# A change to a kernel

A Trainium2 kernel in raw Bass for eight cores. Each change is traced through the code before it is run; then its result is given, and at the end why.

## The inputs

The reference program's inputs, by name, type and shape, before any split over the cores:

~~~text
x: float32 [16, 512, 384]
adj: float32 [16, 512, 512]
L0_gnn_Wq: float32 [384, 384]
L0_gnn_Wk: float32 [384, 384]
L0_gnn_Wv: float32 [384, 384]
L0_gnn_bv: float32 [384]
L0_gnn_Wo: float32 [384, 384]
L0_gnn_bo: float32 [384]
L1_gnn_Wq: float32 [384, 384]
L1_gnn_bq: float32 [384]
L1_gnn_Wk: float32 [384, 384]
L1_gnn_bk: float32 [384]
L1_gnn_Wv: float32 [384, 384]
L1_gnn_bv: float32 [384]
L1_gnn_beta: float32 []
~~~

## The kernel

This version passes the check below. Parts that the changes do not touch are left out, as marked.

~~~python
from contextlib import ExitStack
from concourse import mybir
F32 = mybir.dt.float32
F32R = mybir.dt.float32r
ALU = mybir.AluOpType
ACT = mybir.ActivationFunctionType
P = 128
CORES = 8
ALL_GRAPHS = 16
B = ALL_GRAPHS // CORES
N, D, H = 512, 384, 12
HD = D // H
GH = P // HD
G = H // GH
C = N // P
HALF = N // 2
BLOCKS = 2 * G
WAVES = G * C
SLOTS_OF_UNIT = GH * WAVES
HELD = 2
RING = 3
WORK = 4
MASKED = -9000000000000000.0
LN_EPS = 1e-5
BIG = 3.0e38
DMA = 16
PIECES = 9
FIRST_PIECES, SECOND_PIECES = 3, 6
ONE = 2
PARTS = {"x": 1, "q": 1, "k": 2, "v": 2, "n": 1, "w": 1, "r": 1}
FREED_AFTER = {"t": 1, "x": 2, "q": 2, "k": 3, "v": 3, "n": 2, "r": 2, "w": 2}
FIRST_STEPS = [("q", 0), ("k", 0), 0, 1, 2, 3]
SCHEDULES = {
# ... lines 34 to 48 left out
        ("k", "next", 0, 32), ("v", "next", 0, 35), ("v", "next", 1, 36), ("v", "next", 2, 39),
        ("q", "next", 1, 39), ("v", "next", 3, 42), ("k", "next", 1, 45)],
    (1, 1): [
        ("n", "post", 0, 7), ("n", "post", 1, 8), ("n", "post", 2, 9), ("n", "post", 3, 11),
        ("q", "own", 2, 14), ("k", "own", 2, 16), ("n", "own", 0, 46), ("n", "own", 1, 46)],
}
ON_DVE = {
    (0, 0): (2, 5, 7, 14, 20, 23, 27, 29, 35, 36, 42, 43),
    (0, 1): (2, 3, 13, 16, 21, 25, 28, 31, 32, 39, 46),
    (1, 0): (1, 3, 6, 7, 10, 12, 17, 22, 27, 28, 31, 32, 38, 39, 44, 45),
    (1, 1): (4, 7, 14, 17, 22, 26, 30, 31, 33, 35, 36, 39, 40, 43, 44, 45),
}
SPLIT_ATTENDED = (12, 13, 14)
BIAS_SLOTS = (36, 40, 44, 47)
NORM_SLOT = (21, 14)
NORMED_SLOT = (23, 24)
WEIGH_AT = (4, 4, 4, 4)
O_COPY_AT = 6
UNITS = tuple(ON_DVE)
class Unit:
    def __init__(self, layer, graph):
        self.layer, self.graph = layer, graph
    def before(self):
        return Unit(self.layer, self.graph - 1) if self.graph or not self.layer else Unit(0, B - 1)
LAST = Unit(1, B - 1)
class Signal:
    def __init__(self, sem, layer0=1, layer1=None):
        self.sem = sem
        self.per = (layer0, layer0 if layer1 is None else layer1)
    def at(self, unit, count):
        return unit.graph * self.per[unit.layer] + unit.layer * B * self.per[0] + count
    def begun(self, unit, count):
        return self.at(unit, count) > 0
def is_last(unit):
    return unit.layer == LAST.layer and unit.graph == LAST.graph
def place(t):
    wave, h = t // GH, t % GH
    block = wave // 2
    return block, block // 2, block % 2, wave % 2, h
def two_layer_graph_attention(nc, x, x_turned, adj, wq0, wk0, wv0, bv0, wo0, bo0,
                              wq1, bq1, wk1, bk1, wv1, bv1, beta, out):
    with ExitStack() as ctx:
        def sb(name, shape, dt=F32):
            return ctx.enter_context(nc.sbuf_tensor(name, [P] + shape, dt))
        def signal(name, layer0=1, layer1=None):
            return Signal(ctx.enter_context(nc.semaphore(name)), layer0, layer1)
# ... lines 95 to 115 left out
        xT_lo = sb("xT_lo", [G, N], F32R)
        attT_hi, attT_lo = xT_hi, xT_lo
        qk = sb("qk", [2, 4, N], F32R)
        v_sb = sb("v_sb", [G, C, P])
        minus_s = sb("minus_s", [HELD, GH, N])
        probs = minus_s
        probsT = sb("probsT", [2, GH, C, HALF])
        minus_max = sb("minus_max", [RING, 2, GH])
        sums = sb("sums", [RING, 2, GH])
        live_row = sb("live_row", [C, H])
        rinv = sb("rinv", [C, H])
        oT = sb("oT", [G, N])
        stats = sb("stats", [C, 6])
# ... lines 129 to 131 left out
        ps_s = ctx.enter_context(nc.psum_tensor("ps_s", [P, GH, N], F32))
        ps_work = ctx.enter_context(nc.psum_tensor("ps_work", [P, WORK, N], F32))
# ... lines 134 to 139 left out
        w_pool_hi, w_pool_out = signal("w_pool_hi"), signal("w_pool_out")
# ... lines 141 to 143 left out
        xT_next_hi = signal("xT_next_hi")
        xin_loaded = [signal(f"xin_loaded{i}") for i in range(B)]
        raw_loaded = signal("raw_loaded", 2 * DMA)
        scored = signal("scored", SLOTS_OF_UNIT)
        maxed = signal("maxed", SLOTS_OF_UNIT)
        expd = signal("expd", SLOTS_OF_UNIT)
        turned = signal("turned", SLOTS_OF_UNIT)
        turned_out_act, turned_out_dve = signal("turned_out_act"), signal("turned_out_dve")
        o_ready, o_out = signal("o_ready", BLOCKS), signal("o_out", BLOCKS)
        inverting = signal("inverting", 3 * BLOCKS, 0)
        inverted = signal("inverted", BLOCKS)
        spread_out = signal("spread_out", G, 0)
        bias_masked = signal("bias_masked", 0, C)
        bias_out = signal("bias_out", C)
# ... lines 158 to 173 left out
        def nodes(t, unit):
            return t[unit.graph].rearrange("(c p) d -> p c d", p=P)
        def features(t):
            return t.rearrange("(t p) n -> p t n", p=P)
        def wide(tile):
            return tile.rearrange("p (t n) -> p t n", t=G)
        first_raw = probsT[:].rearrange("p b h c q -> p (b h c q)")
        xT_raw = wide(first_raw[:, 0:G * N])
        v_raw = wide(first_raw[:, G * N:G * N + G * D])
        xT_next_raw = wide(scratch[:].rearrange("p c d -> p (c d)"))
        q_raw = wide(x_rows[:, 1].rearrange("p c d -> p (c d)")[:, 0:G * D])
        k_raw = wide(oT[:].rearrange("p g n -> p (g n)")[:, 0:G * D])
        one, rest, every = slice(0, P), slice(P, D), slice(0, D)
# ... lines 187 to 191 left out
        def parts_of(i):
            _, m, columns, landed, factor = pieces[i]
            hi, lo = (wo_hi[:], wo_lo[:]) if m is None else (w_hi[:, m], w_lo[:, m])
            return hi[:, :, columns], lo[:, :, columns], landed[:, :, columns], factor
# ... lines 196 to 200 left out
        def jobs_in(slot, own, post, nxt):
            whose_unit = {"own": own, "post": post, "next": nxt}
            return [(kind, whose_unit[whose], i, slot - start)
                    for kind, whose, i, start in SCHEDULES[own.layer, own.graph] if start <= slot < start + PARTS[kind]]
        def jobs_done(slot, own, post, nxt):
            return [(kind, unit, i) for kind, unit, i, part in jobs_in(slot, own, post, nxt)
                    if part == PARTS[kind] - 1]
        def first_steps():
            return [step if step in range(GH) else (step[0], Unit(0, 0), step[1]) for step in FIRST_STEPS]
        def last_jobs():
            return [("n", LAST, i) for i in range(C // 2, C)]
        def qk_parts(unit, g):
            halves = qk[:, (G * (B * unit.layer + unit.graph) + g) % 2]
            return {"q": (halves[:, 0], halves[:, 1]), "k": (halves[:, 2], halves[:, 3])}
        def two_groups_before(unit, g):
            return (unit, g - 2) if g >= 2 else (unit.before(), G + g - 2)
        def weighed_at(slot, own, post):
            if slot > 2 * GH:
                return own, slot // (2 * GH) - 1
            return None if post is None else (post, BLOCKS - 1)
        def key(kind, unit, i):
            return kind, unit.layer, unit.graph, i
        def seats():
            taken, until, holder = {}, [0] * WORK, [None] * WORK
            def take(kind, unit, i, freed):
                seat = min(range(WORK), key=lambda n: until[n])
                taken[key(kind, unit, i)] = seat, holder[seat]
                until[seat], holder[seat] = freed, (kind, unit, i)
            for n, step in enumerate(first_steps()):
                if not isinstance(step, int):
                    take(*step, n - 100)
            slots_before = [0]
            def unit(own, post, nxt):
                for slot in range(SLOTS_OF_UNIT):
                    now = slots_before[0] + slot
                    take("t", own, slot, now + FREED_AFTER["t"])
                    weighed = weighed_at(slot, own, post)
                    if slot % (2 * GH) == WEIGH_AT[0] and weighed is not None:
                        take("o", *weighed, now - WEIGH_AT[0] + O_COPY_AT + 0.9)
                    for kind, its_unit, i, part in jobs_in(slot, own, post, nxt):
                        if part == 0:
                            take(kind, its_unit, i, now + FREED_AFTER[kind])
                slots_before[0] += SLOTS_OF_UNIT
            units(unit)
            take("o", LAST, BLOCKS - 1, slots_before[0] + 1)
            for n, (kind, its_unit, i) in enumerate(last_jobs()):
                take(kind, its_unit, i, slots_before[0] + 2 + n)
            return taken
        def coming(slot, own, nxt):
            unit, t = (own, slot + GH) if slot + GH < SLOTS_OF_UNIT else (nxt, slot + GH - SLOTS_OF_UNIT)
            return None if unit is None else (unit, t)
        def copied_by_dve(unit, slot):
            return slot in ON_DVE[unit.layer, unit.graph]
        def turned_out(unit, t):
            place_in_order = UNITS.index((unit.layer, unit.graph))
            if t < 0:
                place_in_order, t = place_in_order - 1, t + SLOTS_OF_UNIT
            if place_in_order < 0:
                return None
            on_dve = [slot in ON_DVE[u] for u in UNITS[:place_in_order + 1] for slot in range(SLOTS_OF_UNIT)]
            on_dve = on_dve[:place_in_order * SLOTS_OF_UNIT + t + 1]
            return (turned_out_dve.sem, sum(on_dve)) if on_dve[-1] else (turned_out_act.sem, on_dve.count(False))
        seat_of = seats()
        def seat(kind, unit, i):
            return ps_work[:, seat_of[key(kind, unit, i)][0]]
        def seat_left(kind, unit, i):
            before = seat_of[key(kind, unit, i)][1]
            if before is None:
                return None
            kind, unit, i = before
            if kind == "t":
                return turned_out(unit, i)
            done = o_out if kind == "o" else job_out[kind]
            return done.sem, done.at(unit, i + 1)
        block = ctx.enter_context(nc.Block())
        @block.sync
        def _(sp):
            def load_weight(i):
                source, _, columns, landed, _ = pieces[i]
                sp.dma_start(landed[:, :, columns], features(source)[:, :, columns]).then_inc(w_loaded[i].sem, DMA)
            def load_raw_weight(i):
                if i > SECOND_PIECES:
                    sp.wait_ge(w_pool_out.sem, i - FIRST_PIECES)
                load_weight(i)
            def load_adj(unit, half):
                if bias_out.begun(unit, 2 * half):
                    sp.wait_ge(bias_out.sem, bias_out.at(unit, 2 * half))
                sp.dma_start(adj_raw, nodes(adj, unit)[:, 2 * half:2 * half + 2, :]).then_inc(raw_loaded.sem, DMA)
            def load_xin(graph):
                sp.dma_start(x_rows[:, graph], nodes(x, Unit(0, graph))).then_inc(xin_loaded[graph].sem, DMA)
            def store(unit):
                for c in range(C):
                    sp.wait_ge(normed.sem, normed.at(unit, c + 1))
                    sp.dma_start(out[unit.graph, P * c:P * c + P], x_rows[:, unit.graph, c]).then_inc(stored.sem, DMA)
            def unit(own, post, nxt):
                starting = post is None
                switching = nxt is not None and nxt.layer != own.layer
                if switching:
                    sp.wait_ge(bias_out.sem, bias_out.at(own, C))
                    load_raw_weight(6)
                if starting:
                    sp.wait_ge(w_pool_out.sem, 1)
                    sp.wait_ge(first_lo_out.sem, 1)
                    load_weight(5)
                    sp.wait_ge(v_placed.sem, v_placed.at(own, G))
                    sp.dma_start(xT_next_raw, features(x_turned[1])).then_inc(xT_next_loaded.sem, DMA)
                if switching:
                    load_raw_weight(7)
                elif nxt is not None:
                    load_adj(nxt, 0)
                if starting:
                    sp.wait_ge(w_pool_out.sem, 3)
                    load_xin(1)
                if switching:
                    load_raw_weight(8)
                if post is not None and post.layer:
                    store(post)
                if nxt is not None:
                    if switching:
                        sp.wait_ge(w_pool_out.sem, 6)
                        load_adj(nxt, 0)
                    load_adj(nxt, 1)
            first = Unit(0, 0)
            load_weight(0)
            load_weight(1)
            for t in range(G):
                sp.dma_start(xT_raw[:, t], x_turned[0, P * t:P * t + P]).then_inc(xT_loaded[t].sem, DMA)
            load_adj(first, 0)
            for i in (2, 3, 4):
                load_weight(i)
            sp.dma_start(bv_row[:, 0, :], bv0.partition_broadcast(P)).then_inc(setup_loaded.sem, DMA)
            sp.dma_start(bv_row[:, 1, :], bv1.partition_broadcast(P)).then_inc(setup_loaded.sem, DMA)
            sp.dma_start(bo_row[:], bo0.partition_broadcast(P)).then_inc(setup_loaded.sem, DMA)
            sp.dma_start(beta_col[:], beta.partition_broadcast(P)).then_inc(setup_loaded.sem, DMA)
            sp.dma_start(bq_col[:], bq1.rearrange("(g p) -> p g", p=P),
                         allow_slow_non_contiguous=True).then_inc(setup_loaded.sem, DMA)
            sp.dma_start(bk_col[:], bk1.rearrange("(g p) -> p g", p=P),
                         allow_slow_non_contiguous=True).then_inc(setup_loaded.sem, DMA)
            load_adj(first, 1)
            load_xin(0)
            units(unit)
            store(LAST)
            sp.wait_ge(stored.sem, B * C * DMA)
        @block.gpsimd
        def _(pool):
            def factors(which, columns):
                return factor_col[:, which, None, None].to_broadcast([P, G, columns])
            def split_weight(i):
                hi, lo, landed, factor = parts_of(i)
                n = i - FIRST_PIECES
                pool.wait_ge(w_loaded[i].sem, DMA)
                if i >= SECOND_PIECES:
                    read_by = job_ready["vqk"[i - SECOND_PIECES]]
# ... lines 354 to 383 left out
            def att_lo_part(unit, g):
                pool.wait_ge(att_hi_out.sem, att_hi_out.at(unit, g + 1))
                pool.tensor_tensor(attT_lo[:, g, :], oT[:, g, :], attT_hi[:, g, :].bitcast(F32),
                                   ALU.subtract).then_inc(att_lo_out.sem, 1)
# ... lines 388 to 417 left out
            def unit(own, post, nxt):
                switching = nxt is not None and nxt.layer != own.layer
                if post is None:
                    for c in range(2, C):
                        make_bias(own, c)
                    for g in range(2):
                        place_values(own, g)
                place_values(own, 2)
                if post is None:
                    split_weight(5)
                    add_output_bias(own)
                    split_next_x(own)
                elif post.layer == 0:
                    pool.wait_ge(v_placed.sem, v_placed.at(own, G))
                    for g in range(G):
                        spread_inverse(post, g)
                    if switching:
                        split_weight(6)
                    for g in range(G):
                        att_lo_part(post, g)
                    if switching:
                        split_weight(7)
                else:
                    add_residual(post, range(C))
                if post is not None:
                    invert_deviation(post, 1, slice(0, C))
                if switching:
                    pool.wait_ge(normed.sem, normed.at(post, C))
                    split_weight(8)
                    add_output_bias(own)
                if nxt is not None:
                    for c in range(C):
                        make_bias(nxt, c)
                    place_values(nxt, 0)
                    place_values(nxt, 1)
# ... lines 453 to 470 left out
        def _(pe):
# ... lines 472 to 478 left out
            def cols(tile, *at):
                lead, (a, b) = at[:-1], at[-1]
                return lambda t: tile[(slice(None), *lead, t, slice(a, b))]
# ... lines 482 to 493 left out
            def job(kind, unit, i, part, ps_job):
                of = PARTS[kind]
                w, xT = (w_hi, w_lo), (xT_hi, xT_lo)
                if kind == "x":
                    if i == 0:
                        pe.wait_ge(normed.sem, normed.at(Unit(0, unit.graph), C))
                    for c in range(C):
                        mm = pe.transpose(ps_job[:, P * c:P * c + P], x_rows[:, unit.graph, c, P * i:P * i + P],
                                          ident[:])
                elif kind in "qk":
                    m = "qk".index(kind)
                    if kind == "q" and i == unit.layer == unit.graph == 0:
                        mm = first_query_product(ps_job)
                    else:
                        pe.wait_ge(job_out["x"].sem, job_out["x"].at(unit, G))
                        if unit.layer or i:
                            pe.wait_ge(w_pool_out.sem, 5 + m if unit.layer else 1 + m)
                        else:
                            pe.wait_ge(first_lo_out.sem, 1 + m)
                        mm = products(ps_job, [cols(t, m, (P * i, P * i + P)) for t in w],
                                      [cols(t, (0, N)) for t in xT], part, of)
                elif kind == "v":
                    if i == 0 and part == 0:
                        pe.wait_ge(job_out["x"].sem, job_out["x"].at(unit, G))
                        weights_split, count = (w_pool_out, 4) if unit.layer else (first_lo_out, 3)
                        pe.wait_ge(weights_split.sem, count)
                    mm = products(ps_job[:, 0:D], [cols(t, (P * i, P * i + P)) for t in xT],
                                  [cols(t, 2, (0, D)) for t in w], part, of)
                elif kind == "n":
                    if i % 2 == 0:
                        pe.wait_ge(o_out.sem, o_out.at(unit, BLOCKS - 1 + i // 2))
                    for g in range(G):
                        mm = pe.transpose(ps_job[:, P * g:P * g + P], oT[:, g, P * i:P * i + P], ident[:])
                elif kind == "r":
                    pe.wait_ge(spread_out.sem, spread_out.at(unit, i + 1))
                    for c in range(C):
                        mm = pe.transpose(ps_job[:, P * c:P * c + P], spread[:, i, P * c:P * c + P], ident[:])
                elif kind == "w":
                    if i == 0:
                        pe.wait_ge(w_pool_out.sem, 3)
                        pe.wait_ge(att_lo_out.sem, att_lo_out.at(unit, G))
                    mm = products(ps_job[:, 0:D], [cols(t, (P * i, P * i + P)) for t in (attT_hi, attT_lo)],
                                  [cols(t, (0, D)) for t in (wo_hi, wo_lo)], part, of)
                if part == of - 1:
                    mm.then_inc(job_ready[kind].sem, 1)
            def wait_for_seat(kind, unit, i):
                left = seat_left(kind, unit, i)
                if left is not None:
                    pe.wait_ge(*left)
# ... lines 543 to 546 left out
            def score(unit, wave):
                g, c = wave // C, wave % C
                if c == 0:
                    pe.wait_ge(job_out["q"].sem, job_out["q"].at(unit, g + 1))
                    pe.wait_ge(job_out["k"].sem, job_out["k"].at(unit, g + 1))
                parts = qk_parts(unit, g)
                for term, (i, j) in enumerate(((0, 0), (1, 0), (0, 1))):
                    for h in range(GH):
                        t, rows = GH * wave + h, slice(HD * h, HD * h + HD)
                        if term == 0 and maxed.begun(unit, t - GH + 1):
                            pe.wait_ge(maxed.sem, maxed.at(unit, t - GH + 1))
                        mm = pe.matmul(ps_s[:, h, :], parts["q"][i][rows, P * c:P * c + P], parts["k"][j][rows],
                                       start=(term == 0), stop=(term == 2), tile_position=(HD * h, 0))
                        if term == 2:
                            mm.then_inc(scored.sem, 1)
            def turn(unit, t):
                wait_for_seat("t", unit, t)
                pe.wait_ge(expd.sem, expd.at(unit, t + 1))
                to = seat("t", unit, t)
                for kc in range(C):
                    mm = pe.transpose(to[:, P * kc:P * kc + P], probs[:, t // GH % HELD, t % GH, P * kc:P * kc + P],
                                      ident[:])
                mm.then_inc(turned.sem, 1)
            def weigh_values(unit, b, kc):
                g, half = b // 2, b % 2
                if half == 0 and kc == 0:
                    pe.wait_ge(v_placed.sem, v_placed.at(unit, g + 1))
                if kc == 0:
                    end = 2 * GH * (b + 1)
                    for t in {copied_by_dve(unit, t): t for t in range(end - 2 * GH, end)}.values():
                        pe.wait_ge(*turned_out(unit, t))
                    wait_for_seat("o", unit, b)
                to = seat("o", unit, b)
                for h in range(GH):
                    mm = pe.matmul(to[HD * h:HD * h + HD, HALF * half:HALF * half + HALF],
                                   v_sb[:, g, kc, HD * h:HD * h + HD], probsT[:, b % 2, h, kc, :],
                                   start=(kc == 0), stop=(kc == C - 1))
                if kc == C - 1:
                    mm.then_inc(o_ready.sem, 1)
            def unit(own, post, nxt):
                for slot in range(SLOTS_OF_UNIT):
                    scoring = coming(slot, own, nxt)
                    if scoring is not None and slot % GH == 0:
                        score(scoring[0], scoring[1] // GH)
                    turn(own, slot)
                    weighed = weighed_at(slot, own, post)
                    if weighed is not None:
                        for kc in [kc for kc, at in enumerate(WEIGH_AT) if at == slot % (2 * GH)]:
                            weigh_values(*weighed, kc)
                    for todo in jobs_in(slot, own, post, nxt):
                        side_job(*todo)
# ... lines 598 to 610 left out
        def _(act):
            def split_weight(i):
                hi, _, landed, factor = parts_of(i)
                act.wait_ge(w_loaded[i].sem, DMA)
                act.activation(hi, landed, ACT.Copy, scale=factor).then_inc(first_hi_out.sem, 1)
            def job(kind, unit, i):
                if kind not in "xqkv":
                    return
                ps_job = seat(kind, unit, i)
                act.wait_ge(job_ready[kind].sem, job_ready[kind].at(unit, i + 1))
                if kind == "v":
                    if i == 0 and v_placed.begun(unit, 0):
                        act.wait_ge(v_placed.sem, v_placed.at(unit, 0))
                        post = unit.before().before()
                        if post.layer:
                            act.wait_ge(summed.sem, summed.at(post, C))
                        elif post.graph >= 0:
                            act.wait_ge(job_ready["r"].sem, job_ready["r"].at(post, G))
                    act.activation(v_new[:, i, :], ps_job[:, 0:D], ACT.Copy).then_inc(job_out["v"].sem, 1)
                    return
                if kind == "x":
                    act.activation(xT_hi[:, i, :], ps_job, ACT.Copy).then_inc(job_hi[kind].sem, 1)
                    return
                covered_unit, covered = two_groups_before(unit, i)
                if scored.begun(covered_unit, GH * C * (covered + 1)):
                    act.wait_ge(scored.sem, scored.at(covered_unit, GH * C * (covered + 1)))
                hi = qk_parts(unit, i)[kind][0]
                if unit.layer:
                    col = (bq_col if kind == "q" else bk_col)[:, i:i + 1]
                    done = act.activation(hi, ps_job, ACT.Identity, bias=col)
                else:
                    done = act.activation(hi, ps_job, ACT.Copy)
                done.then_inc(job_hi[kind].sem, 1)
            def att_hi_part(unit, own, g):
                act.wait_ge(job_ready["k"].sem, job_ready["k"].at(own, G))
                act.wait_ge(job_out["r"].sem, job_out["r"].at(unit, g + 1))
                act.activation(attT_hi[:, g, :], oT[:, g, :], ACT.Copy).then_inc(att_hi_out.sem, 1)
            def exponentials(unit, t):
                b, _, _, c, h = place(t)
                if t % (2 * GH) == 0:
                    if inverted.begun(unit, b - RING + 1):
                        act.wait_ge(inverted.sem, inverted.at(unit, b - RING + 1))
                act.wait_ge(maxed.sem, maxed.at(unit, t + 1))
                act.activation(probs[:, t // GH % HELD, h, :], minus_s[:, t // GH % HELD, h, :], ACT.Exp,
                               bias=minus_max[:, b % RING, c, h:h + 1], scale=-1.0,
                               accum_out=sums[:, b % RING, c, h:h + 1]).then_inc(expd.sem, 1)
            def turned_copy(unit, t):
                b, _, _, c, h = place(t)
                if o_ready.begun(unit, b - 1):
                    act.wait_ge(o_ready.sem, o_ready.at(unit, b - 1))
                act.wait_ge(turned.sem, turned.at(unit, t + 1))
                act.activation(probsT[:, b % 2, h, :, P * c:P * c + P], seat("t", unit, t).rearrange("p (c q) -> p c q", c=C),
                               ACT.Copy).then_inc(turned_out_act.sem, 1)
            def o_copy(unit, b):
                g, half = b // 2, b % 2
                before = unit.before()
                act.wait_ge(o_ready.sem, o_ready.at(unit, b + 1))
                if before.layer and g == 0:
                    act.wait_ge(job_ready["n"].sem, job_ready["n"].at(before, 2 * half + 2))
                elif not before.layer and half == 0 and att_lo_out.begun(before, g + 1):
                    act.wait_ge(att_lo_out.sem, att_lo_out.at(before, g + 1))
                cols = slice(HALF * half, HALF * half + HALF)
                act.activation(oT[:, g, cols], seat("o", unit, b)[:, cols], ACT.Copy).then_inc(o_out.sem, 1)
            def unit(own, post, nxt):
                for slot in range(SLOTS_OF_UNIT):
                    if slot:
                        for todo in jobs_done(slot - 1, own, post, nxt):
                            job(*todo)
                    if post is not None and post.layer == 0 and slot in SPLIT_ATTENDED:
                        att_hi_part(post, own, SPLIT_ATTENDED.index(slot))
                    if slot % (2 * GH) == O_COPY_AT:
                        if slot > 2 * GH:
                            o_copy(own, slot // (2 * GH) - 1)
                        elif post is not None:
                            o_copy(post, BLOCKS - 1)
                    if not copied_by_dve(own, slot):
                        turned_copy(own, slot)
                    scoring = coming(slot, own, nxt)
                    if scoring is not None:
                        exponentials(*scoring)
            split_weight(0)
            split_weight(1)
            for t in range(G):
                act.wait_ge(xT_loaded[t].sem, DMA)
                act.activation(xT_hi[:, t, :], xT_raw[:, t, :], ACT.Copy).then_inc(xT_first_hi.sem, 1)
            split_weight(2)
            for step in first_steps():
                if isinstance(step, int):
                    exponentials(Unit(0, 0), step)
                else:
                    job(*step)
            act.wait_ge(first_lo_out.sem, 3)
            act.wait_ge(w_pool_out.sem, 2)
            act.wait_ge(setup_scaled.sem, 1)
            units(unit)
            o_copy(LAST, BLOCKS - 1)
        @block.vector
        def _(dve):
            def carry_wait():
                dve.sem_inc(waits_carried.sem, 1)
# ... lines 711 to 715 left out
            def finish_bias(unit, c):
                dve.wait_ge(bias_masked.sem, bias_masked.at(unit, c + 1))
                dve.scalar_tensor_tensor(bias[:, c, :], adj_raw[:, c % 2, :], beta_col[:, 0:1], bias[:, c, :], ALU.mult,
                                         ALU.add).then_inc(bias_out.sem, 1)
            def maxima(unit, t):
                b, g, half, c, h = place(t)
                if h == 0 and g == 0:
                    dve.wait_ge(bias_out.sem, bias_out.at(unit, 2 * half + c + 1))
                dve.wait_ge(scored.sem, scored.at(unit, t + 1))
                carry_wait()
                dve.tensor_tensor_reduce(minus_s[:, t // GH % HELD, h, :], ps_s[:, h, :],
                                         bias[:, 2 * half + c, :], -1.0, BIG, ALU.add, ALU.min,
                                         minus_max[:, b % RING, c, h:h + 1]).then_inc(maxed.sem, 1)
            def invert(unit, b):
                g, half = b // 2, b % 2
                at = (slice(None), slice(2 * half, 2 * half + 2), slice(GH * g, GH * g + GH))
                dve.wait_ge(expd.sem, expd.at(unit, 2 * GH * (b + 1)))
                before = unit.before()
                if b == 0 and not before.layer and before.graph >= 0:
                    dve.wait_ge(spread_out.sem, spread_out.at(before, G))
                s, m = sums[:, b % RING], minus_max[:, b % RING]
                if unit.layer:
                    dve.reciprocal(rinv[at], s).then_inc(inverted.sem, 1)
                    return
                dve.reciprocal(rinv[at], s).then_inc(inverting.sem, 1)
                dve.tensor_scalar(live_row[at], s, float(N), None, ALU.is_equal).then_inc(inverting.sem, 1)
                dve.wait_ge(inverting.sem, inverting.at(unit, 3 * b + 2))
                dve.scalar_tensor_tensor(live_row[at], m, 0.0, live_row[at], ALU.is_equal,
                                         ALU.mult).then_inc(inverting.sem, 1)
                dve.wait_ge(inverting.sem, inverting.at(unit, 3 * b + 3))
                dve.tensor_scalar(live_row[at], live_row[at], -1.0, 1.0, ALU.mult, ALU.add)\
                    .then_inc(inverted.sem, 1)
            def turned_copy(unit, t):
                b, _, _, c, h = place(t)
                if o_ready.begun(unit, b - 1):
                    dve.wait_ge(o_ready.sem, o_ready.at(unit, b - 1))
                dve.wait_ge(turned.sem, turned.at(unit, t + 1))
                dve.tensor_copy(probsT[:, b % 2, h, :, P * c:P * c + P],
                                seat("t", unit, t).rearrange("p (c q) -> p c q", c=C)).then_inc(turned_out_dve.sem, 1)
            def row_stats(unit, c):
                dve.wait_ge(summed.sem, summed.at(unit, c + 1))
                dve.bn_stats(stats[:, c, :], x_rows[:, unit.graph, c, :]).then_inc(stats_out.sem, 1)
            def job(kind, unit, i):
                if kind == "v":
                    return
                ps_job = seat(kind, unit, i)
                if kind in job_hi:
                    dve.wait_ge(job_hi[kind].sem, job_hi[kind].at(unit, i + 1))
                    hi, lo = (xT_hi[:, i, :], xT_lo[:, i, :]) if kind == "x" else qk_parts(unit, i)[kind]
                    if kind in "qk" and unit.layer:
                        col = (bq_col if kind == "q" else bk_col)[:, i:i + 1]
                        done = dve.scalar_tensor_tensor(lo, ps_job, col, hi.bitcast(F32), ALU.add, ALU.subtract)
                    else:
                        done = dve.tensor_tensor(lo, ps_job, hi.bitcast(F32), ALU.subtract)
                    done.then_inc(job_out[kind].sem, 1)
                    return
                dve.wait_ge(job_ready[kind].sem, job_ready[kind].at(unit, i + 1))
                if kind == "n":
                    if i % 2 == 0:
                        dve.wait_ge(inverted.sem, inverted.at(unit, BLOCKS - 1 + i // 2))
                    if i == 0:
                        dve.wait_ge(v_placed.sem, v_placed.at(unit, G if is_last(unit) else 2 * G))
                    dve.tensor_tensor(out_rows[:, i, :].rearrange("p (h d) -> p h d", h=H),
                                      ps_job[:, 0:D].rearrange("p (h d) -> p h d", h=H),
                                      rinv[:, i, :, None].to_broadcast([P, H, HD]),
                                      ALU.mult).then_inc(job_out["n"].sem, 1)
                    if i and not is_last(unit):
                        row_stats(unit, i - 1)
                elif kind == "r":
                    if i == G - 1:
                        dve.wait_ge(o_out.sem, o_out.at(unit, BLOCKS))
                    dve.tensor_tensor(oT[:, i, :], ps_job, oT[:, i, :], ALU.mult).then_inc(job_out["r"].sem, 1)
                elif kind == "w":
                    if i == 0:
                        dve.wait_ge(bo_added.sem, bo_added.at(unit, 1))
                    rows = x_rows[:, unit.graph, i, :]
                    dve.tensor_tensor(rows, ps_job[:, 0:D], rows, ALU.add).then_inc(summed.sem, 1)
                    row_stats(unit, i)
            def layer_norm_mean(unit, first, end):
                dve.wait_ge(stats_out.sem, stats_out.at(unit, end))
                carry_wait()
                for c in range(first, end):
                    dve.bn_aggr(mean_var[:, c, :], stats[:, c, :]).then_inc(mean_out.sem, 1)
                dve.wait_ge(mean_out.sem, mean_out.at(unit, end))
                dve.tensor_scalar(var_eps[:, first:end], mean_var[:, first:end, 1], LN_EPS, None, ALU.add)\
                    .then_inc(var_out.sem, 1)
# ... lines 802 to 810 left out
            def unit(own, post, nxt):
                for slot in range(SLOTS_OF_UNIT):
                    if slot % (2 * GH) == C:
                        if slot > 2 * GH:
                            invert(own, slot // (2 * GH) - 1)
                        elif post is not None:
                            invert(post, BLOCKS - 1)
                    scoring = coming(slot, own, nxt)
                    if scoring is not None:
                        maxima(*scoring)
                    if copied_by_dve(own, slot):
                        turned_copy(own, slot)
                    if slot:
                        for todo in jobs_done(slot - 1, own, post, nxt):
                            job(*todo)
                    if nxt is not None and nxt.layer and slot in BIAS_SLOTS:
                        finish_bias(nxt, BIAS_SLOTS.index(slot))
                    if post is not None:
                        if slot == NORM_SLOT[post.layer]:
                            if post.layer:
                                row_stats(post, C - 1)
                            layer_norm_mean(post, 0, C)
                        if 0 <= slot - NORMED_SLOT[post.layer] < C:
                            layer_norm(post, slot - NORMED_SLOT[post.layer])
# ... lines 835 to 860 left out
_INS = ["x", "x_turned", "adj", "L0_gnn_Wq", "L0_gnn_Wk", "L0_gnn_Wv", "L0_gnn_bv", "L0_gnn_Wo", "L0_gnn_bo",
        "L1_gnn_Wq", "L1_gnn_bq", "L1_gnn_Wk", "L1_gnn_bk", "L1_gnn_Wv", "L1_gnn_bv", "L1_gnn_beta"]
_TRANSPOSED = ("L0_gnn_Wq", "L0_gnn_Wk", "L0_gnn_Wv", "L0_gnn_Wo")
_SPLIT = ("x", "x_turned", "adj")
def kernel(**inputs):
# ... lines 866 to 871 left out
    for name in _INS:
# ... lines 873 to 879 left out
        args.append(nc.dram_tensor(f"in_{name}_dram", shape, _mybir.dt.from_np(a.dtype), kind="ExternalInput").ap())
    o = nc.dram_tensor("out_0_dram", (B, N, D), F32, kind="ExternalOutput").ap()
# ... lines 882 to 885 left out
~~~

## The check

Each version is built for the chip and then run in the instruction-level simulator with its race detector on. The run must end, and the outputs must be finite and agree with the reference within bounds. A version can fail by a data race, a semaphore race, a deadlock, NaN or inf, wrong values, a read of memory that it has not written, or a refusal by the build. The simulator fills memory that was never written with NaN and refuses most reads of bytes that still belong to an earlier tile.

## Change 1, to the kernel above

~~~diff
--- before.py
+++ after.py
@@ -52,19 +52,14 @@
         ("n", "post", 0, 7), ("n", "post", 1, 8), ("n", "post", 2, 9), ("n", "post", 3, 11),
         ("q", "own", 2, 14), ("k", "own", 2, 16), ("n", "own", 0, 46), ("n", "own", 1, 46)],
 }
-ON_DVE = {
-    (0, 0): (2, 5, 7, 14, 20, 23, 27, 29, 35, 36, 42, 43),
-    (0, 1): (2, 3, 13, 16, 21, 25, 28, 31, 32, 39, 46),
-    (1, 0): (1, 3, 6, 7, 10, 12, 17, 22, 27, 28, 31, 32, 38, 39, 44, 45),
-    (1, 1): (4, 7, 14, 17, 22, 26, 30, 31, 33, 35, 36, 39, 40, 43, 44, 45),
-}
 SPLIT_ATTENDED = (12, 13, 14)
 BIAS_SLOTS = (36, 40, 44, 47)
 NORM_SLOT = (21, 14)
 NORMED_SLOT = (23, 24)
-WEIGH_AT = (4, 4, 4, 4)
-O_COPY_AT = 6
-UNITS = tuple(ON_DVE)
+WEIGH_AT = (5, 5, 5, 5)
+O_COPY_AT = 7
+HEADS = ((2, 3, 0, 1), (0, 1, 2, 3))
+SWAPPED = 2
 class Unit:
     def __init__(self, layer, graph):
         self.layer, self.graph = layer, graph
@@ -82,9 +77,15 @@
 def is_last(unit):
     return unit.layer == LAST.layer and unit.graph == LAST.graph
 def place(t):
-    wave, h = t // GH, t % GH
-    block = wave // 2
-    return block, block // 2, block % 2, wave % 2, h
+    wave = t // GH
+    block, c = wave // 2, wave % 2
+    return block, block // 2, block % 2, c, HEADS[c][t % GH]
+def swapped_on_dve(unit, t):
+    return t % GH < SWAPPED and not (is_last(unit) and t // (2 * GH) == BLOCKS - 1)
+def swaps_until(unit, t):
+    return sum(swapped_on_dve(unit, n) for n in range(t))
+def turns_until(unit, t):
+    return t - swaps_until(unit, t)
 def two_layer_graph_attention(nc, x, x_turned, adj, wq0, wk0, wv0, bv0, wo0, bo0,
                               wq1, bq1, wk1, bk1, wv1, bv1, beta, out):
     with ExitStack() as ctx:
@@ -119,7 +120,8 @@
         v_sb = sb("v_sb", [G, C, P])
         minus_s = sb("minus_s", [HELD, GH, N])
         probs = minus_s
-        probsT = sb("probsT", [2, GH, C, HALF])
+        probsT = sb("probsT", [2, C, 2, GH, C, HD])
+        swapped = sb("swapped", [2, C, 2 * SWAPPED, C, HD])
         minus_max = sb("minus_max", [RING, 2, GH])
         sums = sb("sums", [RING, 2, GH])
         live_row = sb("live_row", [C, H])
@@ -147,8 +149,10 @@
         scored = signal("scored", SLOTS_OF_UNIT)
         maxed = signal("maxed", SLOTS_OF_UNIT)
         expd = signal("expd", SLOTS_OF_UNIT)
-        turned = signal("turned", SLOTS_OF_UNIT)
-        turned_out_act, turned_out_dve = signal("turned_out_act"), signal("turned_out_dve")
+        turned = signal("turned", SLOTS_OF_UNIT // 2)
+        turned_out = signal("turned_out", SLOTS_OF_UNIT // 2)
+        swap_out = signal("swap_out", SLOTS_OF_UNIT // 2)
+        moved = signal("moved", BLOCKS * C * C * DMA)
         o_ready, o_out = signal("o_ready", BLOCKS), signal("o_out", BLOCKS)
         inverting = signal("inverting", 3 * BLOCKS, 0)
         inverted = signal("inverted", BLOCKS)
@@ -177,7 +181,7 @@
             return t.rearrange("(t p) n -> p t n", p=P)
         def wide(tile):
             return tile.rearrange("p (t n) -> p t n", t=G)
-        first_raw = probsT[:].rearrange("p b h c q -> p (b h c q)")
+        first_raw = probsT[:].rearrange("p b a e h c q -> p (b a e h c q)")
         xT_raw = wide(first_raw[:, 0:G * N])
         v_raw = wide(first_raw[:, G * N:G * N + G * D])
         xT_next_raw = wide(scratch[:].rearrange("p c d -> p (c d)"))
@@ -214,6 +218,8 @@
             return {"q": (halves[:, 0], halves[:, 1]), "k": (halves[:, 2], halves[:, 3])}
         def two_groups_before(unit, g):
             return (unit, g - 2) if g >= 2 else (unit.before(), G + g - 2)
+        def moved_blocks(unit):
+            return BLOCKS - 1 if is_last(unit) else BLOCKS
         def weighed_at(slot, own, post):
             if slot > 2 * GH:
                 return own, slot // (2 * GH) - 1
@@ -233,7 +239,8 @@
             def unit(own, post, nxt):
                 for slot in range(SLOTS_OF_UNIT):
                     now = slots_before[0] + slot
-                    take("t", own, slot, now + FREED_AFTER["t"])
+                    if not swapped_on_dve(own, slot):
+                        take("t", own, slot, now + FREED_AFTER["t"])
                     weighed = weighed_at(slot, own, post)
                     if slot % (2 * GH) == WEIGH_AT[0] and weighed is not None:
                         take("o", *weighed, now - WEIGH_AT[0] + O_COPY_AT + 0.9)
@@ -249,17 +256,6 @@
         def coming(slot, own, nxt):
             unit, t = (own, slot + GH) if slot + GH < SLOTS_OF_UNIT else (nxt, slot + GH - SLOTS_OF_UNIT)
             return None if unit is None else (unit, t)
-        def copied_by_dve(unit, slot):
-            return slot in ON_DVE[unit.layer, unit.graph]
-        def turned_out(unit, t):
-            place_in_order = UNITS.index((unit.layer, unit.graph))
-            if t < 0:
-                place_in_order, t = place_in_order - 1, t + SLOTS_OF_UNIT
-            if place_in_order < 0:
-                return None
-            on_dve = [slot in ON_DVE[u] for u in UNITS[:place_in_order + 1] for slot in range(SLOTS_OF_UNIT)]
-            on_dve = on_dve[:place_in_order * SLOTS_OF_UNIT + t + 1]
-            return (turned_out_dve.sem, sum(on_dve)) if on_dve[-1] else (turned_out_act.sem, on_dve.count(False))
         seat_of = seats()
         def seat(kind, unit, i):
             return ps_work[:, seat_of[key(kind, unit, i)][0]]
@@ -269,7 +265,7 @@
                 return None
             kind, unit, i = before
             if kind == "t":
-                return turned_out(unit, i)
+                return turned_out.sem, turned_out.at(unit, turns_until(unit, i + 1))
             done = o_out if kind == "o" else job_out[kind]
             return done.sem, done.at(unit, i + 1)
         block = ctx.enter_context(nc.Block())
@@ -292,34 +288,53 @@
                 for c in range(C):
                     sp.wait_ge(normed.sem, normed.at(unit, c + 1))
                     sp.dma_start(out[unit.graph, P * c:P * c + P], x_rows[:, unit.graph, c]).then_inc(stored.sem, DMA)
+            def move_block(unit, b):
+                if is_last(unit) and b == BLOCKS - 1:
+                    return
+                sp.wait_ge(swap_out.sem, swap_out.at(unit, swaps_until(unit, 2 * GH * (b + 1))))
+                if o_ready.begun(unit, b - 1):
+                    sp.wait_ge(o_ready.sem, o_ready.at(unit, b - 1))
+                to = probsT[:, b % 2].rearrange("p a e h c q -> p a (e h c q)")
+                for a in range(C):
+                    for kq in range(C):
+                        sp.dma_start(to[HD * kq:HD * kq + HD, a, SWAPPED * P:3 * SWAPPED * P],
+                                     swapped[HD * a:HD * a + HD, b % 2, kq].rearrange("p h c q -> p (h c q)"))\
+                            .then_inc(moved.sem, DMA)
             def unit(own, post, nxt):
                 starting = post is None
                 switching = nxt is not None and nxt.layer != own.layer
-                if switching:
-                    sp.wait_ge(bias_out.sem, bias_out.at(own, C))
-                    load_raw_weight(6)
                 if starting:
                     sp.wait_ge(w_pool_out.sem, 1)
                     sp.wait_ge(first_lo_out.sem, 1)
                     load_weight(5)
+                move_block(own, 0)
+                if starting:
                     sp.wait_ge(v_placed.sem, v_placed.at(own, G))
                     sp.dma_start(xT_next_raw, features(x_turned[1])).then_inc(xT_next_loaded.sem, DMA)
                 if switching:
-                    load_raw_weight(7)
+                    sp.wait_ge(bias_out.sem, bias_out.at(own, C))
+                    load_raw_weight(6)
                 elif nxt is not None:
                     load_adj(nxt, 0)
+                move_block(own, 1)
                 if starting:
                     sp.wait_ge(w_pool_out.sem, 3)
                     load_xin(1)
                 if switching:
+                    load_raw_weight(7)
+                move_block(own, 2)
+                if switching:
                     load_raw_weight(8)
+                move_block(own, 3)
                 if post is not None and post.layer:
                     store(post)
+                if switching:
+                    sp.wait_ge(w_pool_out.sem, 6)
+                    load_adj(nxt, 0)
+                move_block(own, 4)
                 if nxt is not None:
-                    if switching:
-                        sp.wait_ge(w_pool_out.sem, 6)
-                        load_adj(nxt, 0)
                     load_adj(nxt, 1)
+                move_block(own, 5)
             first = Unit(0, 0)
             load_weight(0)
             load_weight(1)
@@ -551,11 +566,12 @@
                     pe.wait_ge(job_out["k"].sem, job_out["k"].at(unit, g + 1))
                 parts = qk_parts(unit, g)
                 for term, (i, j) in enumerate(((0, 0), (1, 0), (0, 1))):
-                    for h in range(GH):
-                        t, rows = GH * wave + h, slice(HD * h, HD * h + HD)
+                    for t in range(GH * wave, GH * wave + GH):
+                        h = place(t)[-1]
+                        rows = slice(HD * h, HD * h + HD)
                         if term == 0 and maxed.begun(unit, t - GH + 1):
                             pe.wait_ge(maxed.sem, maxed.at(unit, t - GH + 1))
-                        mm = pe.matmul(ps_s[:, h, :], parts["q"][i][rows, P * c:P * c + P], parts["k"][j][rows],
+                        mm = pe.matmul(ps_s[:, t % GH, :], parts["q"][i][rows, P * c:P * c + P], parts["k"][j][rows],
                                        start=(term == 0), stop=(term == 2), tile_position=(HD * h, 0))
                         if term == 2:
                             mm.then_inc(scored.sem, 1)
@@ -573,13 +589,14 @@
                     pe.wait_ge(v_placed.sem, v_placed.at(unit, g + 1))
                 if kc == 0:
                     end = 2 * GH * (b + 1)
-                    for t in {copied_by_dve(unit, t): t for t in range(end - 2 * GH, end)}.values():
-                        pe.wait_ge(*turned_out(unit, t))
+                    pe.wait_ge(turned_out.sem, turned_out.at(unit, turns_until(unit, end)))
+                    pe.wait_ge(moved.sem, moved.at(unit, C * C * DMA * min(b + 1, moved_blocks(unit))))
                     wait_for_seat("o", unit, b)
                 to = seat("o", unit, b)
                 for h in range(GH):
                     mm = pe.matmul(to[HD * h:HD * h + HD, HALF * half:HALF * half + HALF],
-                                   v_sb[:, g, kc, HD * h:HD * h + HD], probsT[:, b % 2, h, kc, :],
+                                   v_sb[:, g, kc, HD * h:HD * h + HD],
+                                   probsT[:, b % 2, :, :, h, kc, :].rearrange("p a e q -> p e a q"),
                                    start=(kc == 0), stop=(kc == C - 1))
                 if kc == C - 1:
                     mm.then_inc(o_ready.sem, 1)
@@ -588,7 +605,8 @@
                     scoring = coming(slot, own, nxt)
                     if scoring is not None and slot % GH == 0:
                         score(scoring[0], scoring[1] // GH)
-                    turn(own, slot)
+                    if not swapped_on_dve(own, slot):
+                        turn(own, slot)
                     weighed = weighed_at(slot, own, post)
                     if weighed is not None:
                         for kc in [kc for kc, at in enumerate(WEIGH_AT) if at == slot % (2 * GH)]:
@@ -651,16 +669,16 @@
                     if inverted.begun(unit, b - RING + 1):
                         act.wait_ge(inverted.sem, inverted.at(unit, b - RING + 1))
                 act.wait_ge(maxed.sem, maxed.at(unit, t + 1))
-                act.activation(probs[:, t // GH % HELD, h, :], minus_s[:, t // GH % HELD, h, :], ACT.Exp,
+                act.activation(probs[:, t // GH % HELD, t % GH, :], minus_s[:, t // GH % HELD, t % GH, :], ACT.Exp,
                                bias=minus_max[:, b % RING, c, h:h + 1], scale=-1.0,
                                accum_out=sums[:, b % RING, c, h:h + 1]).then_inc(expd.sem, 1)
             def turned_copy(unit, t):
                 b, _, _, c, h = place(t)
                 if o_ready.begun(unit, b - 1):
                     act.wait_ge(o_ready.sem, o_ready.at(unit, b - 1))
-                act.wait_ge(turned.sem, turned.at(unit, t + 1))
-                act.activation(probsT[:, b % 2, h, :, P * c:P * c + P], seat("t", unit, t).rearrange("p (c q) -> p c q", c=C),
-                               ACT.Copy).then_inc(turned_out_act.sem, 1)
+                act.wait_ge(turned.sem, turned.at(unit, turns_until(unit, t + 1)))
+                act.activation(probsT[:, b % 2, :, c, h], seat("t", unit, t).rearrange("p (c a q) -> p a c q", c=C, a=C),
+                               ACT.Copy).then_inc(turned_out.sem, 1)
             def o_copy(unit, b):
                 g, half = b // 2, b % 2
                 before = unit.before()
@@ -683,7 +701,7 @@
                             o_copy(own, slot // (2 * GH) - 1)
                         elif post is not None:
                             o_copy(post, BLOCKS - 1)
-                    if not copied_by_dve(own, slot):
+                    if not swapped_on_dve(own, slot):
                         turned_copy(own, slot)
                     scoring = coming(slot, own, nxt)
                     if scoring is not None:
@@ -719,11 +737,11 @@
                                          ALU.add).then_inc(bias_out.sem, 1)
             def maxima(unit, t):
                 b, g, half, c, h = place(t)
-                if h == 0 and g == 0:
+                if t % GH == 0 and g == 0:
                     dve.wait_ge(bias_out.sem, bias_out.at(unit, 2 * half + c + 1))
                 dve.wait_ge(scored.sem, scored.at(unit, t + 1))
                 carry_wait()
-                dve.tensor_tensor_reduce(minus_s[:, t // GH % HELD, h, :], ps_s[:, h, :],
+                dve.tensor_tensor_reduce(minus_s[:, t // GH % HELD, t % GH, :], ps_s[:, t % GH, :],
                                          bias[:, 2 * half + c, :], -1.0, BIG, ALU.add, ALU.min,
                                          minus_max[:, b % RING, c, h:h + 1]).then_inc(maxed.sem, 1)
             def invert(unit, b):
@@ -745,13 +763,14 @@
                 dve.wait_ge(inverting.sem, inverting.at(unit, 3 * b + 3))
                 dve.tensor_scalar(live_row[at], live_row[at], -1.0, 1.0, ALU.mult, ALU.add)\
                     .then_inc(inverted.sem, 1)
-            def turned_copy(unit, t):
-                b, _, _, c, h = place(t)
-                if o_ready.begun(unit, b - 1):
-                    dve.wait_ge(o_ready.sem, o_ready.at(unit, b - 1))
-                dve.wait_ge(turned.sem, turned.at(unit, t + 1))
-                dve.tensor_copy(probsT[:, b % 2, h, :, P * c:P * c + P],
-                                seat("t", unit, t).rearrange("p (c q) -> p c q", c=C)).then_inc(turned_out_dve.sem, 1)
+            def swap(unit, t):
+                b, _, _, c, _ = place(t)
+                if t % (2 * GH) == 0 and moved.begun(unit, C * C * DMA * (b - 1)):
+                    dve.wait_ge(moved.sem, moved.at(unit, C * C * DMA * (b - 1)))
+                dve.wait_ge(expd.sem, expd.at(unit, t + 1))
+                dve.transpose(swapped[:, b % 2, :, SWAPPED * c + t % GH].rearrange("p k c q -> p c k q"),
+                              probs[:, t // GH % HELD, t % GH, :].rearrange("p (c k q) -> p c k q", c=C, k=C))\
+                    .then_inc(swap_out.sem, 1)
             def row_stats(unit, c):
                 dve.wait_ge(summed.sem, summed.at(unit, c + 1))
                 dve.bn_stats(stats[:, c, :], x_rows[:, unit.graph, c, :]).then_inc(stats_out.sem, 1)
@@ -815,11 +834,13 @@
                             invert(own, slot // (2 * GH) - 1)
                         elif post is not None:
                             invert(post, BLOCKS - 1)
+                    if slot % GH == 0:
+                        for t in range(slot, slot + GH):
+                            if swapped_on_dve(own, t):
+                                swap(own, t)
                     scoring = coming(slot, own, nxt)
                     if scoring is not None:
                         maxima(*scoring)
-                    if copied_by_dve(own, slot):
-                        turned_copy(own, slot)
                     if slot:
                         for todo in jobs_done(slot - 1, own, post, nxt):
                             job(*todo)
~~~

### Trace

1. The diff, hunk by hunk.
 - Constants: `ON_DVE` and `UNITS` go. `WEIGH_AT` becomes 5, `O_COPY_AT` becomes 7. `HEADS` and `SWAPPED = 2` are new.
 - `place` permutes heads. `swapped_on_dve`, `swaps_until` and `turns_until` are new.
 - Buffers: `probsT` becomes `[2, C, 2, GH, C, HD]`, and `swapped` is new.
 - Semaphores: `turned` is halved; `turned_out`, `swap_out` and `moved` are added.
 - Seats: a "t" seat is taken only for unswapped slots, and `seat_left` uses `turned_out`.
 - SP: `move_block` is new, and the loads are reordered around six calls of it.
 - PE: score order, turns only for unswapped slots, new waits and a new moving pattern in `weigh_values`.
 - ACT: exponentials index `t % GH`, and the copy has a new layout.
 - DVE: `turned_copy` goes, `swap` comes at each fourth slot.

2. Head order. With c=0, t%4 = 0,1,2,3 gives h = 2,3,0,1; with c=1 it gives 0,1,2,3. The score goes to bank `ps_s[:, t % GH]`, rows from h. Maxima and exponentials use the same `t % GH` for data and h for `minus_max` and `sums`. The bank guard is `maxed.at(unit, t - GH + 1)`, the previous tile with the same t%4. This closes.

3. Do the transposed values land correctly? The input is probs[32a+i, 128c+32k+j]. The 32×32 blocks give swapped[32a+j, k, head slot, c, i]. The DMA for (a, kq) copies partitions 32a.. to partitions 32kq.., columns 256:768 of the (e h c q) run. One h is 128 elements and one e is 512, so 256:768 is e=0, h=2,3, then e=1, h=0,1. The swapped head slots `SWAPPED * c + t % GH` are 0,1 (c=0: h 2,3) and 2,3 (c=1: h 0,1). They match. The partition is 32kq+j, the key inside chunk c, as a PE transpose would give. The ACT copy writes `probsT[:, b % 2, :, c, h]` as [a, kc, q] from "(c a q) -> a c q". PE reads "p a e q -> p e a q", which is query 128e+32a+q, 256 columns. Values agree.

4. Coverage and counts. Per block of 8 slots, t%4 < 2 gives 4 swaps and 4 turns. Per unit that is 24 of each, equal to `SLOTS_OF_UNIT // 2`. Block 5 of the last unit is all turns: turns_until(48) = 20+8 = 28, and no later unit follows, so the base is unharmed. `moved` there stops at 5·256 through `moved_blocks`. `move_block` returns early for it. Closed.

5. Space. `probsT` keeps 8192 elements per partition. `swapped` has 2·4·4·4·32 = 4096 fp32, 16 KiB. Other tiles are in omitted lines, so no total can be formed.

6. WAR on `probs`. Maxima of wave w+1 at slots 4w.. write the buffer of wave w-1. Its swaps ran earlier on the same DVE queue, before wave w's maxima, whose `maxed` PE waits for before the score of wave w+1; the PE turns of wave w-1 are issued before the score of wave w+1, and maxima wait on `scored`. PE matmuls complete in program order. Closed.

7. The raw tensors inside `probsT`. Block 0's DMA writes columns 256:768, 1280:1792 and 2304:2816 (among others) of the half that held `xT_raw` (0:1536) and `v_raw` (1536:2688). SP waits `first_lo_out` 1, `w_pool_out` 1 and `swap_out` 4. Whether the third low part is finished by then depends on the DVE start-up, which is omitted. This stays unresolved and carries no weight.

8. SP order and deadlock. Block b's swaps end at DVE slot 8b+4, and its weighing is at PE slot 8b+13. `store(post)` comes after move 3 and needs `normed`, DVE slots 24 to 27, while weigh 3 is at slot 37. `load_adj(nxt, 0)` after move 0 needs `bias_out` of own, four finished by the maxima of waves 0 to 3. For switching, `w_pool_out` 6 comes before move 4, whose weighing is at slot 45. Pool's split 8 needs `normed` of post by slot 26 and load 8, issued after move 2. No cycle shows in the printed lines; Pool's split is omitted.

9. Now `moved`. Each block issues 16 DMAs of +16, 256 in all, onto one semaphore. PE waits `moved.at(unit, C * C * DMA * min(b + 1, ...))`, that is 256 for block 0 of the first unit. Can increments of block 1 help meet it? The SP conditions for move 1 are `swap_out` ≥ 8 and, as `o_ready.begun(unit, 0)` is false for the first unit, nothing else in `move_block`. Between moves 0 and 1, SP waits `v_placed`, issues `xT_next_raw`, and runs `load_adj(nxt, 0)`, waiting on `bias_out`. None waits on `moved`.

10. Can `swap_out` reach 8 before PE passes its wait? The last swap of block 1 is t=13, issued by DVE at slot 12. It needs `expd` 14, which ACT issues at slot 9. That needs `maxed` 14 and `scored` 14, with wave 3 scored by PE at slot 8. PE's wait for block 0 is at slot 13. The swap at t=8 waits only if `moved.begun(unit, 256*(1-1))`, which is 0 and false. Thus nothing orders block 0's 256 increments before block 1's DMAs are issued.

11. Middle trip, b=3. Move 3 needs `o_ready` 2 (blocks 0 and 1 weighed) and `swap_out` 16. The DVE swap at t=24 waits `moved` ≥ 512, blocks 0 and 1. Block 2's copies may still be in flight while block 3's are issued, and PE's wait for 768 at slot 29 can be met by a mixture. The DVE wait guarding reuse of `swapped` has the same weakness: block 2's swap waits 256 while block 1's copies can already be adding. The two halves of the buffers double it up, so two blocks in flight is the normal permitted state.

12. Does queue order save it? All copies are issued from SP. The Trainium skill's page on DMA says completion is not FIFO per issuing engine, and that two DMAs in flight sharing one semaphore can pass a threshold with the later one's increments before the earlier has landed. Each copy has 32 partitions as its slowest dimension, so it uses 16 engines, each adding one separately. A slow engine of block 0 can be masked by fast engines on block 1.

13. Contrast with the other loads. `xT_loaded`, `w_loaded` and `xin_loaded` have one semaphore per transfer. The printed second `load_adj` waits for `bias_out` to reach 2 when `begun`, so each `raw_loaded` increment is consumed before the next. `stored` is waited only for its full total. `moved` alone has intermediate thresholds with unordered later increments.

14. Consequence on data: if the wait passes early, PE reads `probsT` bytes still being written. That race has the ambiguous wait as its cause; with timing kind, the copies finish in order and values come right, but the detector judges order rather than luck.

15. Weighing. Geometry, counts and seats close. The certain fault is the `moved` threshold for block 0, which block 1's increments can meet. It exists on the dependency graph for the first unit and repeats throughout. A data race on `probsT` is the same fault under another name and ranks second. A start-up overlap with `v_raw` stays possible. The forecast is a semaphore race.

Verdict before the run: it fails with a semaphore race (chance of passing: 17 in 100).

### Result

The version failed with a semaphore race.

~~~text
SemaphoreRace: SP (I-95) increments semaphore 132:moved from 256 to 272 and is not ordered after PE (I-932)'s wait for it >= 256, which can be met by SP (I-74) (incremented it to 16), SP (I-75) (incremented it to 32), SP (I-76) (incremented it to 48), SP (I-77) (incremented it to 64), SP (I-78) (incremented it to 80), SP (I-79) (incremented it to 96), SP (I-80) (incremented it to 112), SP (I-81) (incremented it to 128), SP (I-82) (incremented it to 144), SP (I-83) (incremented it to 160), SP (I-84) (incremented it to 176), SP (I-85) (incremented it to 192), SP (I-86) (incremented it to 208), SP (I-87) (incremented it to 224), SP (I-88) (incremented it to 240), SP (I-89) (incremented it to 256) and also by SP (I-75) (incremented it to 32), SP (I-76) (incremented it to 48), SP (I-77) (incremented it to 64), SP (I-78) (incremented it to 80), SP (I-79) (incremented it to 96), SP (I-80) (incr
~~~

## Trying a fix

Steps 9 to 12 found it: SP I-74 to I-89 are block 0's sixteen copies, I-95 begins block 1's, and PE I-932 is the wait for 256. The message is cut. Semaphores by block parity suffice; the `moved` wait in DVE's `swap` gets the same cure.

~~~diff
--- before.py
+++ after.py
@@ -153,5 +153,5 @@
         turned_out = signal("turned_out", SLOTS_OF_UNIT // 2)
         swap_out = signal("swap_out", SLOTS_OF_UNIT // 2)
-        moved = signal("moved", BLOCKS * C * C * DMA)
+        moved = [signal(f"moved{i}", BLOCKS // 2 * C * C * DMA) for i in range(2)]
         o_ready, o_out = signal("o_ready", BLOCKS), signal("o_out", BLOCKS)
         inverting = signal("inverting", 3 * BLOCKS, 0)
@@ -219,6 +219,4 @@
         def two_groups_before(unit, g):
             return (unit, g - 2) if g >= 2 else (unit.before(), G + g - 2)
-        def moved_blocks(unit):
-            return BLOCKS - 1 if is_last(unit) else BLOCKS
         def weighed_at(slot, own, post):
             if slot > 2 * GH:
@@ -300,5 +298,5 @@
                         sp.dma_start(to[HD * kq:HD * kq + HD, a, SWAPPED * P:3 * SWAPPED * P],
                                      swapped[HD * a:HD * a + HD, b % 2, kq].rearrange("p h c q -> p (h c q)"))\
-                            .then_inc(moved.sem, DMA)
+                            .then_inc(moved[b % 2].sem, DMA)
             def unit(own, post, nxt):
                 starting = post is None
@@ -591,5 +589,6 @@
                     end = 2 * GH * (b + 1)
                     pe.wait_ge(turned_out.sem, turned_out.at(unit, turns_until(unit, end)))
-                    pe.wait_ge(moved.sem, moved.at(unit, C * C * DMA * min(b + 1, moved_blocks(unit))))
+                    if not (is_last(unit) and b == BLOCKS - 1):
+                        pe.wait_ge(moved[half].sem, moved[half].at(unit, C * C * DMA * (g + 1)))
                     wait_for_seat("o", unit, b)
                 to = seat("o", unit, b)
@@ -766,6 +765,6 @@
             def swap(unit, t):
                 b, _, _, c, _ = place(t)
-                if t % (2 * GH) == 0 and moved.begun(unit, C * C * DMA * (b - 1)):
-                    dve.wait_ge(moved.sem, moved.at(unit, C * C * DMA * (b - 1)))
+                if t % (2 * GH) == 0 and moved[b % 2].begun(unit, C * C * DMA * (b // 2)):
+                    dve.wait_ge(moved[b % 2].sem, moved[b % 2].at(unit, C * C * DMA * (b // 2)))
                 dve.wait_ge(expd.sem, expd.at(unit, t + 1))
                 dve.transpose(swapped[:, b % 2, :, SWAPPED * c + t % GH].rearrange("p k c q -> p c k q"),
~~~

Block b's copies follow `o_ready` for block b-2, hence PE's wait for it, and follow block b's swaps, hence DVE's wait. Each parity gains 768 per unit; the last block, which has no copies, needs no wait. Block 0's copies follow `expd` 6, which ACT gives after waiting for `first_lo_out` 3, so the old raw bytes are free. One more semaphore is used. Left-out schedules could still hide a seat deadlock. Chance of passing: 85 in 100.

The patched version passed the check.

The run confirms the patch on the simulator; a chip was not tried. It cures the fault and adds no further order: the copies, their buffers and the two blocks in flight stay as the change set them. The forecast's seat deadlock was a guess at left-out schedules, and none showed. PE's and DVE's hunks were not tested apart. No other printed wait shows the same slip; those on `setup_loaded` are left out.

## Why change 1 failed

By the Trainium skill's DMA page, when two DMAs in flight share a semaphore, a wait meant for the earlier one alone can be met in part by the later one's increments. Block 1's copies are ordered neither after PE's wait for 256 nor after block 0's copies, which that wait is meant to count. Before the change, ACT and DVE filled `probsT`, each counting its own copies in order on its own semaphore.

A chip can be harmed (not run). The page says completion is not FIFO per issuing engine and reports stale reads from such sharing, so PE could read `probsT` before block 0's copies land.

The trace in hindsight. The trace's forecast was right, for the true cause. Steps 9 and 10 decided it.

Step 15's "repeats throughout" has one exception: in the last unit block 5 is not moved, so block 4's threshold is the final total.

Step 13's "`moved` alone" rests on left-out lines, since the waits on `setup_loaded` are not printed. Step 7 is wrong that the third low part hangs on the omitted DVE start-up; the try's forecast gives the order that settles it, through `expd` 6. Step 15's possible overlap with `v_raw` rests on the same miss.

DVE's other start-up readers of the raw tensors, the space total of step 5 and, in step 8, Pool's split stand in left-out lines and stayed open. The patched version keeps those lines and passed, which settles them for the simulator only. The `probsT` race, ranked second, is the same fault, and the patched version does not have it.

To carry over. When a change streams double-buffered DMA copies onto one semaphore, check for each intermediate wait that the next buffer's copies are ordered after that wait or after the copies that it counts; otherwise add such an order, or give each buffer in flight its own semaphore.
